# A change to a kernel

A Trainium2 kernel in Tile. Each change is traced through the code before it is run; then its result is given, and at the end why.

## The inputs

From the reference program:

~~~python
kernel_name = 'mk_gnn_preln_d2_gnn_r32_a7c874'
~~~

The reference program's inputs, by name, type and shape:

~~~text
x: float32 [3125, 128]
src: int32 [103125]
dst: int32 [103125]
edge_type_16: int32 [103125]
L0_gnn_W0: float32 [128, 256]
L0_gnn_b0: float32 [256]
L0_gnn_W1: float32 [256, 256]
L0_gnn_b1: float32 [256]
L0_gnn_W2: float32 [256, 256]
L0_gnn_b2: float32 [256]
L0_gnn_W3: float32 [256, 128]
L0_gnn_b3: float32 [128]
L0_gnn_a0: float32 [1]
L0_gnn_a1: float32 [1]
L0_gnn_a2: float32 [1]
L0_gnn_g0: float32 [256]
L0_gnn_beta0: float32 [256]
L0_gnn_g1: float32 [256]
L0_gnn_beta1: float32 [256]
L0_gnn_g2: float32 [256]
L0_gnn_beta2: float32 [256]
L1_gnn_W: float32 [3, 16, 128, 128]
L1_gnn_root: float32 [3, 128, 128]
L1_gnn_bias: float32 [3, 128]
~~~

## The kernel

This version passes the check below. Parts that the changes do not touch are left out, as marked.

~~~python
from contextlib import ExitStack
import math
import concourse.bass as bass
import concourse.tile as tile
from concourse import mybir
from concourse.bass import ds
from concourse.masks import make_identity
from concourse._compat import with_exitstack
F32 = mybir.dt.float32
F16 = mybir.dt.float16
BF = mybir.dt.bfloat16
I32 = mybir.dt.int32
# ... lines 13 to 18 left out
P = 128
# ... lines 20 to 22 left out
NR = 16
D = 128
H = 256
E = 103125
EC = 806
# ... lines 28 to 36 left out
GA, TA, CA = 8, 3, 13
RA = 32 * TA
IA = NB * GA
GR, TR, CR = 64, 18, 7
RR = 7 * TR
# ... lines 42 to 44 left out
GS, TS, CT = 16, 5, 6
def windows(size, tiles):
    found = []
    for k in range(tiles):
        lo = max(n for n in range(size) if 33 * n + 5 * math.sqrt(32 * n) <= P * k)
        hi = min([n for n in range(size) if 33 * (n + 1) - 5 * math.sqrt(32 * (n + 1)) >= P * (k + 1)] + [size - 1])
        found.append((lo, hi))
    return found
def bounds(win, size, tiles):
    lows, highs = {}, {}
    for k, (lo, hi) in enumerate(win):
        highs[lo] = min(highs.get(lo, tiles * P), P * k)
# ... lines 57 to 62 left out
def general(ctx: ExitStack, tc: tile.TileContext, a: dict, out: bass.AP):
# ... lines 64 to 67 left out
    ps_a = ctx.enter_context(tc.tile_pool(name="ps_a", bufs=4, space=PSUM))
# ... lines 69 to 94 left out
    with tc.tile_pool(name="prep", bufs=1) as prep, tc.tile_pool(name="pw", bufs=2) as pw:
# ... lines 96 to 98 left out
        last = E - (P - 1) * EC
        for t, name, fill in ((dst_i, "dst", NP - 1), (src_i, "src", 0), (typ_i, "edge_type_16", 0)):
# ... lines 101 to 103 left out
            nc.sync.dma_start(t[P - 1:, :last], v[(P - 1) * EC:].rearrange("(p j) -> p j", p=1))
# ... lines 105 to 117 left out
        nc.vector.scalar_tensor_tensor(c_f, hi_f, float(NR), typ_i, op0=ALU.mult, op1=ALU.add)
# ... lines 119 to 122 left out
        def bucket(b):
            oh = pw.tile([P, EC], BF, name="oh")
# ... lines 125 to 134 left out
        before = prep.tile([P, P], F32, name="before")
        nc.vector.tensor_scalar(before, iota_f, pidx, None, op0=ALU.is_gt)
# ... lines 137 to 160 left out
        ones_e = prep.tile([P, EC], BF, name="ones_e")
# ... lines 162 to 178 left out
        for j in range(EC):
# ... lines 180 to 185 left out
            scatters.append(s)
# ... lines 187 to 223 left out
    for i in range(3):
        t = row(f"L0_gnn_a{i}", 1)
        nc.scalar.activation(t, t, AF.Sigmoid)
        sig.append(t)
# ... lines 228 to 230 left out
    for i, wd in ((1, H), (2, H), (3, D)):
        t = keep.tile([P, 2, wd], F32, name=f"W{i}")
        nc.scalar.dma_start(t, a[f"L0_gnn_W{i}"].rearrange("(k p) o -> p k o", p=P))
        Wn.append(t)
# ... lines 235 to 375 left out
def index_edges(tc, a, c_d, s_d, h_d, dinv, viol):
    nc = tc.nc
    with ExitStack() as x:
# ... lines 379 to 386 left out
        last = E - (P - 1) * EC
        for t, name, fill, q in ((dst_i, "dst", NP, nc.sync), (src_i, "src", 0, nc.scalar),
                                 (typ_i, "edge_type_16", 0, nc.sync)):
            v = a[name]
            nc.vector.memset(t[96:, last:], fill)
            for p0, p1 in ((0, 112), (112, P - 1)):
                q.dma_start(t[p0:p1, :], v[p0 * EC:p1 * EC].rearrange("(p j) -> p j", j=EC))
            q.dma_start(t[P - 1:, :last], v[(P - 1) * EC:].rearrange("(p j) -> p j", p=1))
# ... lines 395 to 450 left out
        for b in range(NB):
            junk = wk.tile([P, SEG], BF, name="junk")
            nc.vector.tensor_scalar(junk[:, :NSEG], hb, ncol[:, b:b + 1], None, op0=ALU.is_lt, op1=ALU.add,
                                    accum_out=n_seg[:, b:b + 1])
        at = prep.tile([P, NB], F32, name="at")
        nc.vector.tensor_scalar(at, n_seg, -1.0, 0.0, op0=ALU.add, op1=ALU.max)
        nc.vector.tensor_scalar(at, at, float(SEG), None, op0=ALU.mult)
        at_i = prep.tile([P, NB], I32, name="at_i")
        nc.vector.tensor_copy(at_i, at)
        s = prep.tile([P, NB + 1], F32, name="s")
        nc.vector.memset(s, float(E))
        for b in range(NB):
# ... lines 463 to 465 left out
            junk = wk.tile([P, SEG], BF, name="junk")
# ... lines 467 to 470 left out
        nc.vector.tensor_add(s[:, :NB], s[:, :NB], at)
# ... lines 472 to 482 left out
        ok = prep.tile([P, EC], BF, name="ok")
# ... lines 484 to 495 left out
def fits(nc, prep, s_d, viol):
# ... lines 497 to 500 left out
    ok = prep.tile([NGR, wide], BF, name="fit")
# ... lines 502 to 533 left out
def gnn_kernel(ctx: ExitStack, tc: tile.TileContext, a: dict, out: bass.AP):
# ... lines 535 to 546 left out
def regular(ctx: ExitStack, tc: tile.TileContext, a: dict, out: bass.AP, c_d, s_d, h_d, dinv, viol):
# ... lines 548 to 553 left out
    ident_b = keep.tile([P, P], BF, name="ident_b")
    nc.vector.tensor_copy(ident_b, ident)
    ones_b = keep.tile([P, P], BF, name="ones_b")
# ... lines 557 to 582 left out
    with ExitStack() as gx:
# ... lines 584 to 586 left out
        keep3 = ctx.enter_context(tc.tile_pool(name="keep3", bufs=1, side="right"))
        tails = gx.enter_context(ExitStack())
        agt = tails.enter_context(tc.tile_pool(name="agt", bufs=2, side="right"))
        first = gx.enter_context(ExitStack())
        ps_b = gx.enter_context(tc.tile_pool(name="ps_b", bufs=2, space=PSUM))
        ps_a = gx.enter_context(tc.tile_pool(name="ps_a", bufs=4, space=PSUM))
        ps_m = gx.enter_context(tc.tile_pool(name="ps_m", bufs=2, space=PSUM))
        adj_d = [dram.tile([P, NB * 4 * P], BF, name=f"adj_d{q}") for q in range(NQ)]
# ... lines 595 to 597 left out
        x3n = gk.tile([P, NB, 3, H], BF, name="x3a")
        fk = first.enter_context(tc.tile_pool(name="fk", bufs=1))
        x3 = fk.tile([P, NB, 3, D], BF, name="x3")
        v2 = fk.tile([P, CA * RA, 2], F16, name="v2")
        u2 = fk.tile([P, CA * RA, 2], F16, name="u2")
        def gathered_words(pool, rows_, tiles, groups, cols, size):
# ... lines 604 to 624 left out
            at = pool.tile([n, cols], I32, name="at")
            first = s_d[: cols * groups * size].rearrange("(c g e) o -> g c (e o)", c=cols, g=groups)[:, :, 0]
            for k in range(tiles):
                nc.sync.dma_start(at[k * groups:(k + 1) * groups, :], first)
            nc.vector.tensor_scalar(at, at, k_f, None, op0=ALU.add)
            w = pool.tile([n, cols, P], I32, name="w")
            for c in range(cols):
                nc.gpsimd.indirect_dma_start(out=w[:, c, :], out_offset=None, in_=c_d,
                                             in_offset=bass.IndirectOffsetOnAxis(ap=at[:, c:c + 1], axis=0))
# ... lines 634 to 654 left out
        with tc.tile_pool(name="tw", bufs=1) as tw:
            hx = x3n.rearrange("p b s h -> p (b s h)")[:, :2 * NB * D].bitcast(F32).rearrange("p (b d) -> p b d", d=D)
            nc.scalar.dma_start(hx, h_d.rearrange("(b p) d -> p b d", p=P))
            w, at = gathered_words(tw, RA, TA, 32, CA, GA)
            lo_a = tw.tile([RA, 1], F32, name="lo_a")
            for k, (lo, hi) in enumerate(WINA):
# ... lines 661 to 664 left out
            for i in range(3):
# ... lines 666 to 670 left out
                dsig.append(d)
            Wn = []
            for i, (K, wd) in enumerate(((1, H), (2, H), (2, H), (2, D))):
                t = gk.tile([P, K, wd], F32, name=f"W{i}")
                nc.scalar.dma_start(t, a[f"L0_gnn_W{i}"].rearrange("(k p) o -> p k o", p=P))
                Wn.append(t)
# ... lines 677 to 684 left out
            for c in range(0, CA, 5):
# ... lines 686 to 689 left out
                nc.vector.tensor_tensor(rc, dc, at[:, k, None].to_broadcast([RA, n, P]), op=ALU.subtract)
# ... lines 691 to 702 left out
        def hot(pool, numbers, table, width, t0, n, name, room=None, wide=None):
# ... lines 704 to 709 left out
        def aggregate(x3_, adj, q, halves, F, steps=iter(()), pool=agt):
# ... lines 711 to 719 left out
            t = pool.tile([P, halves if pool is not agt else 2, 512], F32, name="at_s")
# ... lines 721 to 726 left out
        def tail_steps(i, q, t, x3n):
            cs = agt.tile([P, 4, H], F32, name="cs")
            for j, b in enumerate(nodes(q)):
# ... lines 730 to 740 left out
            for j, b in enumerate(nodes(q)):
# ... lines 742 to 769 left out
        oneh = first.enter_context(tc.tile_pool(name="oneh", bufs=2))
# ... lines 771 to 783 left out
        before = other_rows()
        for q in range(NQ):
            adj = ap_.tile([P, NB, 4 * P], BF, name="adj")
            for jj, j in enumerate(nodes(q)):
                for g8 in range(0, 16, 8):
                    t0 = (j // 2) * RA + 16 * (j % 2) + g8
                    hot_v = [hot(oneh, iota_k, v2, ((hi + 1 - lo) * NB + 1) // 2 * 2, t0 + 32 * k, 8, f"ov{k}")
                             for k, (lo, hi) in enumerate(WINA)]
                    hot_u = [hot(oneh, iota_k, u2, P, t0 + 32 * k, 8, f"ou{k}") for k in range(TA)]
                    next(before, None)
                    for g in range(0, 8, 2):
                        pb = ps_b.tile([P, 512], F32, name="p_b")
                        for gg in range(2):
                            for k, (lo, hi) in enumerate(WINA):
                                nc.tensor.matmul(pb[:, gg * IA + lo * NB:gg * IA + (hi + 1) * NB], hot_u[k][:, g + gg, :],
                                                 hot_v[k][:, g + gg, :(hi + 1 - lo) * NB], start=(gg == 0 and k == 0),
                                                 stop=(gg == 1 and k == TA - 1), skip_group_check=True)
                        n0 = jj * P + (g8 + g) * GA
                        nc.scalar.copy(adj[:, :, n0:n0 + 2 * GA].rearrange("p i (h n) -> p i h n", h=2),
                                       pb[:, :2 * IA].rearrange("p (h n i) -> p i h n", h=2, n=GA))
# ... lines 804 to 812 left out
        first.close()
        late = gx.enter_context(ExitStack())
        lp = late.enter_context(tc.tile_pool(name="late", bufs=1))
        x3_ = lp.tile([P, NB, 3, H], BF, name="x3b")
        slots_d = dram.tile([4, NB * CT, P], F16, name="slots_d")
        key_s = keep3.tile([P, 4, NB, CT, 2], F16, name="key_s")
        key_x = keep3.tile([P, NB, 2], F16, name="key_x")
        src_x = keep3.tile([P, 4], I32, name="src_x")
        codes_d = dram.tile([NB, P], F16, name="codes_d")
        flag2 = keep3.tile([1, 1], I32, name="flag2")
        def slot_tiles():
            NT = TS * NB
# ... lines 825 to 827 left out
            with tc.tile_pool(name="sc", bufs=1) as sc, tc.tile_pool(name="sw", bufs=1) as sw:
# ... lines 829 to 845 left out
                at = sc.tile([NT, 4], I32, name="at")
                rows_s = s_d[: NB * P].rearrange("(b p) o -> b (p o)", p=P)
                for k in range(TS):
                    nc.sync.dma_start(at[k * NB:(k + 1) * NB, :], rows_s[:, 0:4 * GS:GS])
                nc.vector.tensor_scalar(at, at, k_f, None, op0=ALU.add)
                s5 = sc.tile([NB, 5], I32, name="s5")
                nc.sync.dma_start(s5, rows_s[:, 0:5 * GS:GS])
# ... lines 853 to 864 left out
                for q in range(4):
                    fe = sw.tile([P, 6, NT], F32, name="fe")
                    with tc.tile_pool(name="sr", bufs=1) as sr:
                        w = sr.tile([NT, P], I32, name="w")
                        nc.gpsimd.indirect_dma_start(out=w, out_offset=None, in_=c_d,
                                                     in_offset=bass.IndirectOffsetOnAxis(ap=at[:, q:q + 1], axis=0))
# ... lines 871 to 880 left out
                        nc.vector.tensor_scalar(rel, rel, b_f, float(q * GS), op0=ALU.subtract, op1=ALU.subtract)
                        nc.vector.tensor_scalar(v, rel, float(GS), None, op0=ALU.is_lt)
# ... lines 883 to 911 left out
                    with tc.tile_pool(name="si", bufs=1) as si, tc.tile_pool(name="sp", bufs=2) as sp:
# ... lines 913 to 917 left out
                        cell = hot(si, iota_k, c2, NB - 1, 0, NT, "cell")
# ... lines 919 to 952 left out
                    nc.tensor.matmul(pt[:, :NT], below, exh, start=True, stop=False, skip_group_check=True)
                    nc.tensor.matmul(pt[:, :NT], ones_h, pst, start=False, stop=True, skip_group_check=True)
                    nc.tensor.matmul(pt[:, NT:NT + NB], ones_h, exn, start=False, stop=True, skip_group_check=True)
# ... lines 956 to 965 left out
                    nc.vector.scalar_tensor_tensor(tm, til, -float(CT), ex, op0=ALU.add, op1=ALU.mult)
                    nc.vector.tensor_sub(til, til, tm)
                    yield
                    with tc.tile_pool(name="su", bufs=1) as su, tc.tile_pool(name="sv", bufs=3) as sv:
# ... lines 970 to 981 left out
                        for k in range(TS):
                            for t0, n in ((k * NB, 13), (k * NB + 13, 12)):
                                u = hot(sv, iota_k, at2, P, t0, n, "u", 13)
                                for t in range(t0, t0 + n):
                                    b = t % NB
                                    nc.tensor.matmul(po[:, b * 15:(b + 1) * 15], u[:, t - t0, :], F[:, t, :],
                                                     start=(t == 0), stop=(t == NT - 1), skip_group_check=True)
                        sl = su.tile([P, NB, CT], F32, name="sl")
                        pv = po[:, :NB * 15].rearrange("p (b f) -> p b f", f=15)
                        nc.vector.tensor_scalar(sl, pv[:, :, 0:12:2], -1.0, None, op0=ALU.add)
                        nc.vector.tensor_scalar(key_s[:, q, :, :, :],
                                                pv[:, :, 1:12:2][:, :, :, None].to_broadcast([P, NB, CT, 2]), -1.0, None,
                                                op0=ALU.add)
                        nc.vector.tensor_add(xf, xf, pv[:, :, 12:15])
                        if q:
                            nc.vector.tensor_scalar(xk, pv[:, :, 13], 0.0, float(q * GS * NR), op0=ALU.is_gt, op1=ALU.mult)
# ... lines 998 to 1002 left out
                        for h, (r0, n) in enumerate(((0, 72), (72, 78))):
# ... lines 1004 to 1009 left out
                so = ends.enter_context(tc.tile_pool(name="so", bufs=1))
# ... lines 1011 to 1023 left out
                at = so.tile([P, NB], F32, name="at_o")
                nc.vector.tensor_tensor(at, pt[:, :NB], over, op=ALU.mult)
                nc.vector.tensor_scalar(xk, at, float(SP), None, op0=ALU.is_ge, op1=ALU.add, accum_out=viol[:, 13:14])
# ... lines 1027 to 1030 left out
                nc.vector.tensor_add(at, at, pl)
# ... lines 1032 to 1034 left out
                nc.vector.scalar_tensor_tensor(xk, at, 257.0, code, op0=ALU.add, op1=ALU.subtract)
# ... lines 1036 to 1038 left out
                nc.vector.scalar_tensor_tensor(at, at, 1.0, over, op0=ALU.add, op1=ALU.mult)
                at2 = so.tile([P, NB, 2], F16, name="at_o2")
                nc.vector.tensor_scalar(at2, at[:, :, None].to_broadcast([P, NB, 2]), -1.0, None, op0=ALU.add)
                fo = so.tile([P, NB, 2], F16, name="fo")
                nc.vector.tensor_copy(fo, xf[:, :, 0:3:2])
                uo = hot(so, iota_k, at2, P, 0, NB, "uo")
                yield
                pt = ps_b.tile([P, 512], F32, name="p_b")
                for b in range(NB):
                    o = b // SB * 2
                    nc.tensor.matmul(pt[:, o:o + 2], uo[:, b, :], fo[:, b, :], start=(b == 0), stop=(b == NB - 1),
                                     skip_group_check=True)
# ... lines 1051 to 1054 left out
                nc.vector.tensor_scalar(src_x, xs, -1.0, 0.0, op0=ALU.add, op1=ALU.max)
# ... lines 1056 to 1071 left out
        def stream(q):
            adj = ap_.tile([P, NB, 4 * P], BF, name="adj")
# ... lines 1074 to 1088 left out
        def relation_tiles():
            with tc.tile_pool(name="tr", bufs=1) as tr:
                rel2 = tr.tile([P, CR * RR, 2], F16, name="rel2")
                typ2 = tr.tile([P, CR * RR, 2], F16, name="typ2")
                with tc.tile_pool(name="trw", bufs=1) as tw:
                    w, at = gathered_words(tw, RR, TR, 7, CR, GR)
                    yield
                    rel, d_i = relative(tw, w, at)
# ... lines 1097 to 1117 left out
                with tc.tile_pool(name="trc", bufs=1) as tw, tc.tile_pool(name="trh", bufs=2) as th:
# ... lines 1119 to 1123 left out
                    for c in range(CR):
                        for k in range(TR):
                            for g in range(7 * c, 7 * c + 7):
                                seen.setdefault((g // 32, g % 4), []).append((c, k, g))
                    ends = {v[i]: i for v in seen.values() for i in (0, -1)}
                    for c in range(CR):
                        for k0 in range(0, TR, 6):
                            t0 = c * RR + k0 * 7
                            wd = (max(WIN[k][1] - WIN[k][0] for k in range(k0, k0 + 6)) + 2) // 2 * 2
                            hr = hot(th, iota_k, rel2, wd, t0, 42, "hr", wide=18)
                            ht = hot(th, iota_k, typ2, NR, t0, 42, "ht")
                            for t in range(42):
# ... lines 1136 to 1138 left out
                                nc.tensor.matmul(pc[g // 32][o:o + NR, n0 + lo:n0 + hi + 1], ht[:, t, :],
                                                 hr[:, t, :hi + 1 - lo], start=ends.get((c, k, g)) == 0,
                                                 stop=ends.get((c, k, g)) == -1, skip_group_check=True)
# ... lines 1142 to 1148 left out
                        yield
                    wt = tw.tile([GR, 13 * 4, NR], F32, name="wt")
                    for c0 in range(0, 13, 4):
                        n = min(4, 13 - c0)
                        pt = ps_b.tile([P, 512], F32, name="p_b")
                        for c in range(n):
                            nc.tensor.transpose(pt[:GR, c * P:(c + 1) * P], wi[:, c0 + c, :], ident)
                        nc.scalar.copy(wt[:, 4 * c0:4 * (c0 + n), :],
                                       pt[:GR, :n * P].rearrange("p (g r) -> p g r", r=32)[:, :, :NR])
                    nc.sync.dma_start(winv_d[:NGR * GR, :].rearrange("(g n) r -> n g r", n=GR), wt[:, :NGR, :])
                    yield
        xT = keep2.tile([P, NB * P], F32, name="xT")
        X = keep2.tile([P, NB, 3, D], BF, name="X")
        tabs = [dram.tile([NP, 3 * D], BF, name=f"tab{i}") for i in range(2)]
        def store(b, X, table):
            nc.sync.dma_start(table[b * P:(b + 1) * P, :], X[:, b, :, :].rearrange("p s d -> p (s d)"))
        def first_rows(blocks):
            for b in blocks:
                h = wk.tile([P, D], F32, name="hr")
                normed(h, x_sb[:, b, :], b)
                nc.vector.tensor_scalar_max(h, h, 0.0)
                pt = ps_m.tile([P, 512], F32, name="p_m")
                nc.tensor.transpose(pt[:, :P], h, ident)
                nc.scalar.copy(xT[:, b * P:(b + 1) * P], pt[:, :P])
                split(X[:, b, :, :], h, D)
                store(b, X, tabs[0])
        def slots(pool, b):
            sr = pool.tile([P, 4, CT * P], F16, name="sr")
            nc.sync.dma_start(sr, slots_d[:, b * CT:(b + 1) * CT, :].rearrange("q j s -> q (j s)")[None, :, :]
                              .to_broadcast([P, 4, CT * P]))
            cv = pool.tile([P, P], F16, name="cv")
            nc.sync.dma_start(cv, codes_d[b:b + 1, :].to_broadcast([P, P]))
            return sr, cv
        begin = slots(keep2, NB - 1)
        x3 = x3n
        a3 = gx.enter_context(tc.tile_pool(name="a3", bufs=2, side="right"))
        steps = relation_tiles()
        next(steps)
        def residual(q, t):
            pt = ps_m.tile([P, 512], F32, name="p_m")
            b0, n = nodes(q)[0], len(nodes(q))
            for j in range(n):
                nc.tensor.transpose(pt[:, j * P:(j + 1) * P], t[:, 0, j * P:(j + 1) * P], ident)
            nc.vector.tensor_tensor(x_sb[:, b0:b0 + n, :], x_sb[:, b0:b0 + n, :],
                                    rows["b3"][:, None, :].to_broadcast([P, n, D]), op=ALU.add)
            for j, b in enumerate(nodes(q)):
                nc.vector.scalar_tensor_tensor(x_sb[:, b, :], pt[:, j * P:(j + 1) * P], dinv[:, b:b + 1],
                                               x_sb[:, b, :], op0=ALU.mult, op1=ALU.add)
                stats(x_sb[:, b, :], b)
            deviations(b0, b0 + n)
        def between(q, t):
            if q:
                residual(q - 1, t)
                yield
            next(steps, None)
            yield
            if q:
                first_rows(nodes(q - 1)[:2])
                yield
            next(steps, None)
            yield
            if q:
                first_rows(nodes(q - 1)[2:])
                yield
        t = None
        for q in range(NQ):
            other = between(q, t)
            t = aggregate(x3, stream(q), q, 1, D, other, a3)
            for _ in other:
                pass
        for _ in steps:
            pass
        residual(NQ - 1, t)
        first_rows(nodes(NQ - 1))
    touched = [[k for k, (lo, hi) in enumerate(WIN) if lo < 32 * h + 32 and hi >= 32 * h] for h in range(2)]
    def rgcn_mixed(X):
        with ExitStack() as rx:
            wts = rx.enter_context(tc.tile_pool(name="wts", bufs=2))
            xp = rx.enter_context(tc.tile_pool(name="xp", bufs=1))
            edge = rx.enter_context(tc.tile_pool(name="edge", bufs=20))
# ... lines 1229 to 1234 stand in the diff
            wvp = rx.enter_context(tc.tile_pool(name="wvp", bufs=3))
            srp = rx.enter_context(tc.tile_pool(name="srp", bufs=2))
            ps_g = rx.enter_context(tc.tile_pool(name="ps_g", bufs=4, space=PSUM))
            ps_a = rx.enter_context(tc.tile_pool(name="ps_a3", bufs=2, space=PSUM))
            ps_p = rx.enter_context(tc.tile_pool(name="ps_p", bufs=1, space=PSUM))
            ps_m = rx.enter_context(tc.tile_pool(name="ps_m3", bufs=1, space=PSUM))
            pid = rx.enter_context(tc.tile_pool(name="pid", bufs=1)).tile([P, 2], F16, name="pid")
# ... lines 1242 to 1248 stand in the diff
                t = wvp.tile([P, GR * NR], F32, name="wv")
                nc.sync.dma_start(t, winv_d[g * GR:(g + 1) * GR, :].rearrange("n r -> (n r)")[None, :]
                                  .to_broadcast([P, GR * NR]))
                return t
            order = [NB - 1] + list(range(NB - 1))
            coming = [(*begin, [weights(2 * order[0])])]
            def layer(l, X, Xn, todo, late_s):
                table, after = tabs[l % 2], tabs[(l + 1) % 2]
                W = wts.tile([P, NR, D], F32, name="Wr")
                nc.scalar.dma_start(W, a["L1_gnn_W"][l].rearrange("r d o -> d r o"))
                root = wts.tile([P, D], F32, name="root")
                nc.scalar.dma_start(root, a["L1_gnn_root"][l])
                bias = wts.tile([P, 1], F32, name="bias")
                nc.scalar.dma_start(bias, a["L1_gnn_bias"][l].rearrange("(p o) -> p o", o=1))
                gs = None
                def scaled(gs, p, wv, n0):
                    nc.vector.tensor_tensor(gs[:, :, n0:n0 + 32].rearrange("p r n -> p n r"),
                                            p.rearrange("p (n r) -> p n r", r=NR),
                                            wv.rearrange("p (n r) -> p n r", r=NR), op=ALU.mult)
                def gather(pool, at, name):
                    m = pool.tile([P, 3, D], BF, name=name)
                    nc.gpsimd.indirect_dma_start(
                        out=m.rearrange("p s d -> p (s d)"), out_offset=None, in_=table,
                        in_offset=bass.IndirectOffsetOnAxis(ap=at, axis=0))
                    return m
                def project(b0, b1, gs):
                    n, o = min(b1 * P, NGR * GR) - b0 * P, b0 % 2 * P
                    po = ps_m.tile([P, 512], F32, name="p_m")
                    nc.tensor.matmul(po[:, :n], root, xT[:, b0 * P:b0 * P + n], start=True, stop=False)
                    for r in range(NR):
                        nc.tensor.matmul(po[:, :n], W[:, r, :], gs[:, r, o:o + n], start=False, stop=(r == NR - 1))
                    nc.scalar.activation(xT[:, b0 * P:b0 * P + n], po[:, :n], AF.Relu if l < 2 else AF.Identity,
                                         bias=bias)
                def rows_out(b):
                    for m in (min(P, NGR * GR - b * P),):
                        pt = ps_m.tile([P, 512], F32, name="p_m")
                        nc.tensor.transpose(pt[:m, :P], xT[:, b * P:b * P + m], ident)
                        h = wk.tile([P, D], F32, name="hr")
                        if l < 2:
                            if m < P:
                                nc.vector.memset(h, 0.0)
                                nc.vector.tensor_copy(h[:m, :], pt[:m, :P])
                                split(Xn[:, b, :, :], h, D)
                            else:
                                nc.scalar.copy(Xn[:, b, 0, :], pt[:, :P])
                                nc.vector.tensor_sub(h, pt[:, :P], Xn[:, b, 0, :])
                                nc.scalar.copy(Xn[:, b, 1, :], h)
                                nc.vector.tensor_sub(Xn[:, b, 2, :], h, Xn[:, b, 1, :])
                            store(b, Xn, after)
                        else:
                            n1 = min(P, N - b * P)
                            nc.vector.tensor_add(h[:n1, :], pt[:n1, :P], x_sb[:n1, b, :])
                            nc.sync.dma_start(out[b * P:b * P + n1, :], h[:n1, :])
                for at, b in enumerate(order):
                    sr, cv, wv = coming.pop()
                    g, two = 2 * b + 1, 2 * b + 1 < NGR
                    if b % 2 == 0:
                        gs = agg.tile([P, NR, 2 * P], F32, name="gs")
                    t0 = (g // 7) * RR + g % 7
                    GV = gp.tile([P, 3, P], BF, name="GV")
                    nc.vector.tensor_tensor(GV.rearrange("p k (c w) -> p k c w", w=2),
                                            cv.rearrange("p (c w) -> p c w", w=2)[:, None, :, :]
                                            .to_broadcast([P, 3, P // 2, 2]),
                                            pid3[:, :, None, :].to_broadcast([P, 3, P // 2, 2]), op=ALU.is_equal)
                    mV = mp.tile([P, 3 * D], BF, name="mV")
                    msgs = [gather(edge, src_t[:, t0 + 7 * k:t0 + 7 * k + 1], "msg") for k in range(TR if two else 0)]
                    pa, k = None, 0
                    GQ, S, Sx, pb = {}, {}, {}, {}
                    first = at == 0
                    seq = sorted(range(4 * CT), key=lambda t: first and t % CT == CT - 1)
                    S5 = None
                    plan = plans.get(at, plans[None])
# ... lines 1321 to 1327 stand in the diff
                                sr[:, :, (CT - 1) * P:].rearrange("p q (c w) -> p q c w", w=2),
                                pid[:, None, None, :].to_broadcast([P, 4, P // 2, 2]), op=ALU.is_equal)
                            S5 = selp.tile([P, 6, 17 * NR], BF, name="sel")
                            nc.vector.tensor_tensor(
                                S5[:, :4, :GS * NR].rearrange("p j (c w) -> p j c w", w=2),
                                iota_k[:, :GS * NR].rearrange("p (c w) -> p c w", w=2)[:, None, :, :]
                                .to_broadcast([P, 4, GS * NR // 2, 2]),
                                key_s[:, :, b, CT - 1, None, :].to_broadcast([P, 4, GS * NR // 2, 2]), op=ALU.is_equal)
                        for q in range(4):
                            if CT * q not in tiles:
                                continue
                            if first and q > 1:
                                for f in late_s:
                                    f()
                                late_s.clear()
                            G = gp.tile([P, CT * P], BF, name="G")
                            nc.vector.tensor_tensor(G.rearrange("p (c w) -> p c w", w=2),
                                                    sr[:, q, :].rearrange("p (c w) -> p c w", w=2),
                                                    pid[:, None, :].to_broadcast([P, CT * P // 2, 2]), op=ALU.is_equal)
                            S[q] = hotp.tile([P, CT, GS * NR], BF, name="S")
                            nc.vector.tensor_tensor(
                                S[q].rearrange("p j (c w) -> p j c w", w=2),
                                iota_k[:, :GS * NR].rearrange("p (c w) -> p c w", w=2)[:, None, :, :]
# ... lines 1351 to 1357 stand in the diff
                                    key_x[:, b, None, :].to_broadcast([P, 256, 2]), op=ALU.is_equal)
                            GQ[q] = G
                        m = mp.tile([P, 4, 3 * D], BF, name="m")
                        for t in tiles:
                            pg = ps_g.tile([P, 512], F32, name="p_g")
                            for c in range(4):
                                o = 32 * c
                                i = 4 * (t % CT) + c
                                w = GQ[t // CT][:, i * 32:(i + 1) * 32]
                                if S5 is not None:
                                    w = GQ[4][:, t // CT * P + o:t // CT * P + o + 32]
                                nc.tensor.matmul(pg[o:o + 32, :3 * D], w,
                                                 X[:, i, :, :].rearrange("p s d -> p (s d)"), start=True, stop=True)
                            nc.scalar.copy(m[:, tiles.index(t), :], pg[:, :3 * D])
# ... lines 1372 to 1378 stand in the diff
                                coming.append(loads(order[(at + 1) % NB]))
                        for _ in range(plan[batch] if two else 0):
                                if k % 6 == 0:
                                    n6 = max(WIN[j][1] - WIN[j][0] + 1 for j in range(k, k + 6)) * NR
                                    s6 = selp.tile([P, 6, 17 * NR], BF, name="sel")
                                    nc.vector.tensor_tensor(
                                        s6[:, :, :n6].rearrange("p j (c w) -> p j c w", w=2),
                                        iota_k[:, :n6].rearrange("p (c w) -> p c w", w=2)[:, None, :, :]
                                        .to_broadcast([P, 6, n6 // 2, 2]),
                                        key2[:, t0 + 7 * k:t0 + 7 * k + 36:7, None, :].to_broadcast([P, 6, n6 // 2, 2]),
                                        op=ALU.is_equal)
                                if k == 0:
                                    pa = [ps_a.tile([P, 512], F32, name="p_a") for _ in range(2)]
                                lo, hi = WIN[k]
                                for h in range(2):
                                    if k not in touched[h]:
                                        continue
                                    a0, a1 = max(lo, 32 * h), min(hi + 1, 32 * h + 32)
                                    for i in range(3):
                                        nc.tensor.matmul(
                                            pa[h][:, (a0 - 32 * h) * NR:(a1 - 32 * h) * NR], msgs[k][:, i, :],
                                            s6[:, k % 6, (a0 - lo) * NR:(a1 - lo) * NR],
                                            start=(k == touched[h][0] and i == 0),
                                            stop=(k == touched[h][-1] and i == 2), skip_group_check=True)
                                k += 1
                                if k == TR:
                                    for h in range(2):
                                        scaled(gs, pa[h], wv[1][:, h * 512:(h + 1) * 512], b % 2 * P + GR + 32 * h)
                        def rest_rows(mV=mV, GV=GV, b=b):
                            pg = ps_g.tile([P, 512], F32, name="p_g")
                            rows3 = [X[:, b, :, :], X[:, NB - 1, :, :], others[b // SB]]
                            for i in range(3):
# ... lines 1411 to 1417 stand in the diff
                        for pair in sorted({t // 12 for t in tiles}):
                            if pair not in pb:
                                pb[pair] = (ps_a.tile([P, 512], F32, name="p_a") if first else
                                            ps_p.tile([P, 512], F32, name="p_p"))
                        done = [pair for pair in range(2) if max(seq.index(t) for t in range(12 * pair, 12 * pair + 12))
# ... lines 1423 to 1436 stand in the diff
                                                     skip_group_check=True)
                                scaled(gs, pb[pair], wv[0][:, pair * 512:(pair + 1) * 512], b % 2 * P + 32 * pair)
                            if 1 in done and (b % 2 or b >= NB - 3):
                                b0 = b if b >= NB - 3 else b - 1
                                todo.append(lambda: None)
                                todo.append(lambda: project(b0, b + 1, gs))
                                for b1 in range(b0, b + 1):
                                    todo.append(lambda b1=b1: rows_out(b1))
                        late_s.append(spread)
            Xn = xp.tile([P, NB, 3, D], BF, name="Xn")
            todo, late_s = [], []
            for l in range(3):
                layer(l, X, Xn, todo, late_s)
                X, Xn = Xn, X
            for f in late_s:
                f()
            for f in todo:
                f()
    _, (odd,) = nc.values_load_multi_w_load_instructions(
        flag2[0:1, 0:1], min_val=0, max_val=1, skip_runtime_bounds_check_because="a minimum with 1")
    with tc.If(odd == 0) as cmp:
        rgcn_mixed(X)
    with cmp.Else():
        general(tc, a, out)
_INS = ['x', 'src', 'dst', 'edge_type_16', 'L0_gnn_W0', 'L0_gnn_b0', 'L0_gnn_W1', 'L0_gnn_b1', 'L0_gnn_W2',
        'L0_gnn_b2', 'L0_gnn_W3', 'L0_gnn_b3', 'L0_gnn_a0', 'L0_gnn_a1', 'L0_gnn_a2', 'L0_gnn_g0',
        'L0_gnn_beta0', 'L0_gnn_g1', 'L0_gnn_beta1', 'L0_gnn_g2', 'L0_gnn_beta2', 'L1_gnn_W', 'L1_gnn_root',
        'L1_gnn_bias']
def kernel(**inputs):
    import numpy as _np
    import concourse.bacc as _bacc
    from concourse.bass_utils import run_bass_kernel_spmd as _run
    nc = _bacc.Bacc("TRN2", target_bir_lowering=False, num_devices=1)
    arrays, aps = {}, {}
    for name in _INS:
        v = _np.ascontiguousarray(inputs[name])
        arrays[f"in_{name}_dram"] = v
        aps[name] = nc.dram_tensor(f"in_{name}_dram", v.shape, mybir.dt.from_np(v.dtype), kind="ExternalInput").ap()
    out = nc.dram_tensor("out_0_dram", (N, D), F32, kind="ExternalOutput").ap()
    with tile.TileContext(nc) as tc:
        gnn_kernel(tc, aps, out)
    r = _run(nc, [arrays], core_ids=[0])
    return r.results[0]["out_0_dram"]
~~~

## The check

Each version is built for the chip and then run in the instruction-level simulator with its race detector on. The run must end, and the outputs must be finite and agree with the reference within bounds. A version can fail by a data race, a semaphore race, a deadlock, NaN or inf, wrong values, a read of memory that it has not written, or a refusal by the build. The simulator fills memory that was never written with NaN and refuses most reads of bytes that still belong to an earlier tile. Tile gives a tile its slot at its first write; tiles of one tag take their slots in the order in which the code first writes them, while other ready work may be reordered; a deadlock over slots is found when the kernel is built. The race detector takes semaphore waits and drains, with what follows from them, as order. Queue order serves between TensorE's matmuls and transposes, except in the row-tile case below; on another engine it does not order a compute instruction's write after an earlier compute instruction's read, whatever the distance. It also counts as data races, when nothing orders them, two engines on one PSUM bank and 32-partition quadrant, reads included; two matmuls from different row tiles of one tiling mode into one bank and quadrant; and two Pool instructions in which different Q7 cores both read or both write the same 16 partitions, the cores being counted from each operand's start partition. A wait on an engine's compute instruction covers its earlier compute instructions. Most reads of SBUF or PSUM bytes last written under another tensor's name are refused, padding included.

## Change 1, to the kernel above

~~~diff
--- before.py
+++ after.py
@@ -1229,6 +1229,7 @@
             rest = rx.enter_context(tc.tile_pool(name="rest", bufs=4))
             selp = rx.enter_context(tc.tile_pool(name="selp", bufs=3))
             hotp = rx.enter_context(tc.tile_pool(name="hotp", bufs=2))
+            hotx = rx.enter_context(tc.tile_pool(name="hotx", bufs=3))
             gp = rx.enter_context(tc.tile_pool(name="gp", bufs=2))
             mp = rx.enter_context(tc.tile_pool(name="mp", bufs=2))
             agg = rx.enter_context(tc.tile_pool(name="agg", bufs=1))
@@ -1242,7 +1243,7 @@
             iota(nc, pid, [[0, 2]], 1)
             pid3 = xp.tile([P, 3, 2], F16, name="pid3")
             iota(nc, pid3, [[P, 3], [0, 2]], 1)
-            plans = {1: (0, 2, 4, 4, 4, 4), 2: (3, 4, 4, 4, 3, 0), None: (4, 4, 4, 3, 3, 0)}
+            plans = {1: (0, 0, 4, 5, 5, 4), 2: (3, 4, 4, 4, 3, 0), None: (4, 4, 4, 3, 3, 0)}
             def loads(b):
                 return *slots(srp, b), [weights(2 * b)]
             def weights(g):
@@ -1321,7 +1322,7 @@
                     for batch in range(6):
                         tiles = seq[4 * batch:4 * batch + 4]
                         if first and batch == 5:
-                            others = [gather(rest, src_x[:, i:i + 1], "mx") for i in range(4)]
+                            others = {i: gather(rest, src_x[:, i:i + 1], "mx") for i in (3, 0, 1, 2)}
                             GQ[4] = gp.tile([P, CT * P], BF, name="G")
                             nc.vector.tensor_tensor(
                                 GQ[4][:, :4 * P].rearrange("p (q c w) -> p q c w", q=4, w=2),
@@ -1351,7 +1352,7 @@
                                 .to_broadcast([P, CT, GS * NR // 2, 2]),
                                 key_s[:, q, b, :, None, :].to_broadcast([P, CT, GS * NR // 2, 2]), op=ALU.is_equal)
                             if q % 2:
-                                Sx[q // 2] = hotp.tile([P, 512], BF, name="Sx")
+                                Sx[q // 2] = hotx.tile([P, 512], BF, name="Sx")
                                 nc.vector.tensor_tensor(
                                     Sx[q // 2].rearrange("p (c w) -> p c w", w=2),
                                     iota_k[:, q // 2 * 512:(q // 2 + 1) * 512].rearrange("p (c w) -> p c w", w=2),
@@ -1372,7 +1373,7 @@
                         for f in late_s:
                             f()
                         late_s.clear()
-                        if batch == 0:
+                        if batch == (1 if at == 1 else 0):
                             if two:
                                 wv.append(weights(g))
                             if at + 1 < NB or l < 2:
@@ -1411,7 +1412,7 @@
                                 nc.tensor.matmul(pg[:, :3 * D], GV[:, i, :], rows3[i].rearrange("p s d -> p (s d)"),
                                                  start=(i == 0), stop=(i == 2))
                             nc.scalar.copy(mV, pg[:, :3 * D])
-                        if batch == 0 and not first:
+                        if batch == (2 if at == 1 else 0) and not first:
                             rest_rows()
                         if todo:
                             todo.pop(0)()
@@ -1423,14 +1424,17 @@
                                 // 4 == batch]
                         def spread(pb=dict(pb), m=m, S=dict(S), S5=S5, b=b, gs=gs, wv=wv, Sx=dict(Sx), mV=mV,
                                    tiles=tiles, done=done, rest_rows=rest_rows if first and batch == 5 else None):
-                            if rest_rows is not None:
-                                rest_rows()
                             for n, t in enumerate(tiles):
                                 o = t // CT % 2 * GS * NR
                                 hot = S[t // CT][:, t % CT, :] if S5 is None else S5[:, t // CT, :GS * NR]
                                 for i in range(3):
                                     nc.tensor.matmul(pb[t // 12][:, o:o + GS * NR], m[:, n, i * D:(i + 1) * D], hot,
                                                      start=(t % 12 == 0 and i == 0), stop=False, skip_group_check=True)
+                            if done and rest_rows is not None:
+                                todo.insert(0, lambda: late_s.append(lambda: (rest_rows(), finish())))
+                            else:
+                                finish()
+                        def finish(pb=pb, b=b, gs=gs, wv=wv, Sx=Sx, mV=mV, done=done):
                             for pair in done:
                                 for i in range(3):
                                     nc.tensor.matmul(pb[pair], mV[:, i * D:(i + 1) * D], Sx[pair], start=False, stop=(i == 2),
~~~

### Trace

1. The hunks, in diff order.
- Pool `hotx` (bufs=3) is new; it will hold `Sx`, a [P,512] BF tile of 1024 bytes per partition.
- `plans[1]` goes from (0,2,4,4,4,4) to (0,0,4,5,5,4).
- `others` becomes a dict, with the "mx" gathers issued in the order 3,0,1,2.
- `Sx` moves from `hotp` (2 slots) to `hotx` (3 slots).
- At `at == 1`, the block that loads `wv` and `coming` moves from batch 0 to batch 1.
- At `at == 1`, `rest_rows()` moves from batch 0 to batch 2.
- `spread` no longer runs `rest_rows` first. Its tail becomes `finish`, called at once or, where `done and rest_rows is not None`, put off through `todo` and `late_s`.

2. Space: `Sx` had 2×1024 bytes in `hotp` and now has 3×1024 in `hotx`, so growth is 1 KiB per partition. The total cannot be formed from the printed lines, and growth is small.

3. Plan sum: 0+0+4+5+5+4 = 18 = TR, as before (0+2+16 = 18). `if k % 6 == 0` builds s6 at k = 0, 6 and 12. Batch 2 covers k=0..3, batch 3 k=4..8, batch 4 k=9..13, batch 5 k=14..17. `wv[1]` is first needed at k == TR in batch 5, and `wv.append(weights(g))` has run by batch 1. `coming.append` at batch 1 precedes the next block's `coming.pop()`. This closes.

4. `others[b // SB]` takes integer keys 0..3 from the dict, and all four exist. The "mx" pool `rest` has bufs=4, so each of the four gathers of a layer has a slot. Order 3,0,1,2 changes only which arrives first. This closes.

5. `rest_rows()` at `at == 1` in batch 2 writes `mV` of block 0. The first use of that mV is in the finish for pair 0. For a non-first block `seq` is 0..23; tile 11 has index 11 and 11 // 4 = 2, so done = [0] in batch 2. Its spread is appended at the end of batch 2 and runs in batch 3, after the `mV` write. This closes.

6. The name `finish`. Both `spread` and `finish` are defined in the batch loop of `layer`, so `finish` inside `spread` is a free variable, looked up when called. Does the immediate branch get the right one? The spread of batch n is appended at the end of batch n. It runs at `for f in late_s: f()` in batch n+1, or at the earlier flush under `if first and q > 1`. Both stand before batch n+1's `def finish`. So `finish` is still batch n's. Across layers the cell belongs to the old `layer` frame and keeps its last binding. This branch closes.

7. The deferred branch. For `at == 0`, `seq` is sorted with t % 6 == 5 last, so tiles 5, 11, 17, 23 take indices 20..23. Tile 11 is at 21 and tile 23 at 23, and both // 4 give 5. Hence done = [] in batches 0..4 and done = [0, 1] in batch 5, the only batch where `rest_rows` is also not None. Steps by hand:
- at=0, batch 5: `def spread`, `def finish` (done=[0,1], b=24), `late_s.append(spread)`.
- at=1, batch 0: the flush calls spread. It issues the message matmuls, then `todo.insert(0, lambda: late_s.append(...))`. `late_s.clear()` follows.
- at=1, batch 0: `if todo: todo.pop(0)()` runs that lambda, so late_s = [lambda: (rest_rows(), finish())].
- at=1, batch 0: `done` is computed for block 0 (pair 0 completes in batch 2, pair 1 in batch 5), giving []. Then `def finish(pb=pb, ..., done=done)` rebinds the name with done=[]. `late_s.append(spread)`.
- at=1, batch 1: the flush runs the stored lambda. `rest_rows` is the parameter of the old spread, so that part is right. `finish` is read from the cell and is now at=1 batch 0's, whose `for pair in done` has no trips.

8. Could the right `finish` still be reached? Its binding was used only through the name, and the name was replaced before the lambda ran. The defaults of `spread` hold no `finish`. So block 24's finish, with done=[0,1], never runs, in any of the three layers.

9. What falls away for b = NB-1 = 24 (`order[0]`; 25 blocks follow from NB*15 columns with the 13+12 split):
- the closing `Sx` matmuls for both pairs;
- `scaled(gs, pb[pair], ...)` for gs of block 24;
- under `if 1 in done and (b % 2 or b >= NB - 3)`, the appended `project(24, 25, gs)` and `rows_out(24)`.
No other block covers it: blocks 22 and 23 have b0 = b, and lower blocks end at b.

10. Consequence in layer 0. `rows_out(24)` is the only writer of `Xn[:, 24, :, :]` and, through `store(b, Xn, after)`, of rows 3072 and up of `tabs[1]`. `first_rows` fills `X`, `xT` and `tabs[0]`, not `Xn` or `tabs[1]`. Nothing printed writes `tabs[1]` elsewhere.

11. Who reads them in layer 1? `table` is `tabs[1]`. `gather(edge, src_t[...], "msg")` reads it by source node. E / 33 gives 3125 nodes, so sources 3072..3124 are about 1.7 percent of lookups. Block 0 alone makes 18 × 128 lookups, so such rows are practically certain to be read. They are never-written DRAM, NaN by the check. The matmuls in `rest_rows` also read `X[:, NB - 1, :, :]`, now the unwritten part of `Xn`, in SBUF that may last have been written by closed pools.

12. Which is met first? Layer 1's deferred `rest_rows` runs only at at=1, batch 1. The "msg" gathers of at=1 are issued at the start of that block, before it, and need only the table stores and free `edge` slots. So NaN through the gather likely comes ahead of the `X[:, 24]` read. That read, if met first, would be a refusal of unwritten or stale bytes. In layer 2 `out` rows 3072..3124 are not written either.

13. Remaining place: at=0's pb tiles from `ps_a` are written and never evacuated. Their release depends only on their accessors, so no slot cycle follows. `Sx` with three slots is likewise released.

14. Weighing: the lost `finish` is certain on every schedule, since it is decided while the Python code emits instructions. It does not stop the build by the printed lines. The forecast is NaN arriving through the unwritten rows of `tabs[1]`, with a refused read of the `Xn` block as the near alternative.

Verdict before the run: it produces NaN or inf (chance of passing: 3 in 100).

### Result

The version read memory that it had not written, or went out of bounds.

~~~text
RuntimeError: Attempt to read data for sbuf tensor Xn_11416 (id: 1183) accessed memory that's potentially conflicting with
  - x3a_543 (line 598, id: 146)
~~~

## Trying a fix

Steps 7, 8 and 10 hold. Block 24's `rows_out` never fills `Xn[:, 24]`, so `rest_rows` in layer 1 likely reads `Xn_11416` over bytes last held by `x3a_543`. The repair must bind `finish` while `spread` runs, before batch 0 of `at == 1` rebinds that name.

~~~diff
--- before.py
+++ after.py
@@ -1432,5 +1432,5 @@
                                                      start=(t % 12 == 0 and i == 0), stop=False, skip_group_check=True)
                             if done and rest_rows is not None:
-                                todo.insert(0, lambda: late_s.append(lambda: (rest_rows(), finish())))
+                                todo.insert(0, lambda finish=finish: late_s.append(lambda: (rest_rows(), finish())))
                             else:
                                 finish()
~~~

The default is evaluated inside `spread`, where the name still means block 24's `finish`. It then runs in batch 1 of `at == 1`, its `project` is popped in batch 2, and block 0 first writes the single `gs` slot in batch 3. The fourth `wv` load follows the last read of block 24's `wv`, `pa` starts in batch 2, and three `Sx` slots suffice. No space is added. A fault in left-out lines remains possible. Chance of passing: 88 in 100.

The patched version passed the check.

The pass bears out that binding `finish` inside `spread` restores block 24's work, and that the build still fits with this order; the patched version was not run on a chip. The patch cures the fault, adds no order beyond the closing work that the change itself meant to do, and gives up no hunk. The binding need not happen while `spread` runs, as the try says it must: with `def finish` moved above `spread`, a default of `spread` would hold the same function. The run does not show which instruction made the refused read, and it proves no single hunk of the change alone.

## Why change 1 failed

By Python's closure rules, a free variable is looked up when the function runs, whereas a default argument is fixed when the `def` or `lambda` is evaluated. Before the change, the closing work stood in the body of `spread`, whose defaults held that batch's `pb`, `done`, `mV` and `rest_rows`, so no later trip could replace it.

A chip would be harmed too (not run): by the code, the block's sums are dropped, later layers use rows that are stale or that this run never wrote, and the last rows of `out` are never stored.

The trace in hindsight. The cause was right, but the outcome was missed: NaN was forecast, and the refused read was named only as the near alternative. Steps 7 and 8 decided it.

Step 12 is false where it says "NaN through the gather likely comes ahead". Those gathers stand earlier in the code, but that place does not decide which read the run meets first. At `at == 0`, g = 2·24 + 1 = 49, while `relation_tiles` numbers the groups 0..48 (7·CR = 49); so `two` is false there, taking `NGR`, whose line is left out, as 49, and that block gathers no `msgs`. The message names a read of `Xn` in SBUF, not a gather from `tabs[1]`. The deferred `rest_rows` stands in batch 1, and its matmul i = 0 already reads block 24 of what was `Xn` in the layer before.

The result settles step 11's doubt about what last held those bytes: `x3a`. It settles nothing about unwritten rows of `tabs[1]`.

To carry over. When a change defers a call through a lambda in a loop that redefines the called function each trip, check which definition the name holds when the lambda runs, and bind it early, for instance as a default, if it must be this trip's. When ranking the symptoms of lost work, compare where the unwritten data are first read, a gather's own read included; the earlier place of a gather in the code does not decide it.
